# A change to a kernel

A Trainium2 kernel in raw Bass. Each change is traced through the code before it is run; then its result is given, and at the end why.

## The inputs

From the reference program:

~~~python
kernel_name = 'mk_seq_postln_d1_jaxref_r8_ed64c2'
~~~

The reference program's inputs, by name, type and shape:

~~~text
L0_attn_hidden_states: float32 [16, 256, 128]
L0_attn_w_q: float32 [1024, 128]
L0_attn_w_k: float32 [256, 128]
L0_attn_w_v: float32 [256, 128]
L0_attn_w_o: float32 [128, 1024]
L0_attn_w_kgen: float32 [3, 128]
L0_attn_b_kgen: float32 [3]
L0_attn_w_conv: float32 [128, 1, 3]
L0_attn_b_conv: float32 [128]
L0_ffn_wqkv: float32 [2, 128, 1536]
L0_ffn_q_scale: float32 [2, 64]
L0_ffn_k_scale: float32 [2, 64]
L0_ffn_wo: float32 [2, 512, 128]
L0_ffn_ln_g: float32 [2, 128]
L0_ffn_ln_b: float32 [2, 128]
L0_ffn_w1: float32 [2, 128, 682]
L0_ffn_b1: float32 [2, 682]
L0_ffn_w2: float32 [2, 341, 128]
L0_ffn_b2: float32 [2, 128]
~~~

## The kernel

This version passes the check below. Parts that the changes do not touch are left out, as marked.

~~~python
import concourse.bass as bass
from concourse import mybir
from contextlib import ExitStack
import numpy as np
FP32 = mybir.dt.float32
BF16 = mybir.dt.bfloat16
FP32R = mybir.dt.float32r
ALU = mybir.AluOpType
ACT = mybir.ActivationFunctionType
AX = mybir.AxisListType
BATCH, SEQ, DIM = 16, 256, 128
P = 128
TILES = SEQ // P
# ... lines 14 to 18 left out
LAYERS, F_HEADS, F_HD, WINDOW = 2, 8, 64, 64
INNER = F_HEADS * F_HD
F_HID = int(DIM * 4 * 2 / 3)
LN_EPS = 1e-5
PAIR = 2
TURNS = BATCH // PAIR
A_SLOTS = PAIR * TILES
A_STEPS = A_SLOTS * A_KV
E_RING = 8
EXP_LAG, SUM_LAG, NORM_LAG, PV_LAG, OUT_LAG, LN_LAG = 1, 2, 5, 7, 11, 14
F_STEPS = PAIR * TILES
F_ATT_LAG, F_XO_LAG = 1, 2
F_LATE = {"stats": 4, "norm": 5, "residual": 5, "mT": 6, "gates": 6, "mix": 6, "values": 7, "down": 7, "yo": 8, "z": 9}
# ... lines 32 to 40 stand in the diff
        return
    engine.wait_ge(sem, value)
class SharedBanks:
    BEFORE = {"drain2": "drain", "drain": "last", "last": "middle", "middle": "middle", "second": "first", "first": "pre"}
    def __init__(self, order, pre, stride, late, places=None):
        self.order, self.pre, self.stride, self.late = order, pre, stride, late
# ... lines 47 to 56 left out
        return turn in ("drain", "drain2") or turn == "last" and local // (self.stride[kind] // PAIR) >= PAIR
    def before(self, kind, local, turn):
# ... lines 59 to 62 left out
        place, back, shift, at = self.places[own], own - 1, 0, turn
# ... lines 64 to 88 left out
    pre = [("xT", 0), ("gate", 0)] + [(k, m) for g in range(A_KV) for k, per, m in A_PROJECTIONS[g]]
# ... lines 90 to 96 left out
F_PRE = [("hT", 0), ("qk", 0), ("qk", 1), ("qk", 2), ("qk", 3), ("v", 0), ("v", 1), ("qkT", 0), ("qkT", 1), ("hT", 1)]
# ... lines 98 to 115 left out
def build(nc, t):
    ctx = ExitStack()
    with ctx:
        def sb(name, shape, dt=FP32):
            return ctx.enter_context(nc.sbuf_tensor(name, shape, dt))
        def sem(name):
            return ctx.enter_context(nc.semaphore(name))
# ... lines 123 to 161 left out
        xo = [sb(f"xo{r}", [P, DIM]) for r in range(2)]
        wqkv = [sb(f"wqkv{l}", [P, 3 * INNER]) for l in range(LAYERS)]
        wqkv_low = [sb(f"wqkv_low{l}", [P, 3 * INNER], FP32R) for l in range(LAYERS)]
        wqkv_high = [sb(f"wqkv_high{l}", [P, 3 * INNER], FP32R) for l in range(LAYERS)]
        wof = [sb(f"wof{l}", [P, INNER // P, DIM]) for l in range(LAYERS)]
# ... lines 167 to 173 stand in the diff
        qk_scale = [sb(f"qk_scale{l}", [P, 4, F_HD]) for l in range(LAYERS)]
        table = [sb(f"table{l}", [P, TILES, 4, F_HD]) for l in range(LAYERS)]
        mask = sb("mask", [P, TILES, F_KEYS], BF16)
        ident16 = sb("ident16", [P, P], BF16)
        hn = [sb(f"hn{p}", [P, TILES, DIM]) for p in range(PAIR)]
        fhT_high = [sb(f"fhT_high{p}", [P, SEQ], FP32R) for p in range(PAIR)]
# ... lines 180 to 187 left out
        norm2 = sb("norm2", [P, 2, 4 * F_HEADS])
# ... lines 189 to 193 left out
        fE = [probs[:, 4 + r, :].rearrange("p (k a n) -> p k a n", k=2, a=4) for r in range(F_RING)]
# ... lines 195 to 197 left out
        f_rsum = [sb(f"f_rsum{r}", [P, 2, 4]) for r in range(2)]
        foT = [sb(f"foT{r}", [P, INNER // P, P]) for r in range(2)]
        hc = [sb(f"hc{p}", [P, TILES, DIM]) for p in range(PAIR)]
        hT2 = [sb(f"hT2_{p}", [P, SEQ]) for p in range(PAIR)]
        ge = [sb(f"ge{c}", [P, SEQ]) for c in range(F_CHUNKS)]
        uT = [sb(f"uT{p}", [P, F_CHUNKS, SEQ]) for p in range(PAIR)]
        mask32 = uT[1][:, :, :].rearrange("p c n -> p (c n)")[:, 0:TILES * F_KEYS]
        mn = [sb(f"mn{p}", [P, TILES, DIM]) for p in range(PAIR)]
# ... lines 206 to 212 stand in the diff
        mmv = [sb(f"mmv{p}", [P, TILES, 2]) for p in range(PAIR)]
        mrstd = [sb(f"mrstd{p}", [P, 2, TILES]) for p in range(PAIR)]
        zstat = [sb(f"zstat{p}", [P, TILES, 6]) for p in range(PAIR)]
        zmv = [sb(f"zmv{p}", [P, TILES, 2]) for p in range(PAIR)]
        zrstd = [sb(f"zrstd{p}", [P, 2, TILES]) for p in range(PAIR)]
        gate_weights_in, a_weights_in, weights_in = sem("gate_weights_in"), sem("a_weights_in"), sem("weights_in")
        consts_set = sem("consts_set")
        xn_in = [sem(f"xn{p}_in") for p in range(PAIR)]
        xr_in = [sem(f"xr{p}_in") for p in range(PAIR)]
        xo_out = [sem(f"xo{r}_out") for r in range(2)]
        made = {k: sem(f"{k}_made") for k in A_BANKS.stride}
        read = {k: sem(f"{k}_read") for k in A_BANKS.stride}
        wk_ctx_set, gate_exp, gate_step, conv_step, hT_set = (
            sem(n) for n in ("wk_ctx_set", "gate_exp", "gate_step", "conv_step", "hT_set"))
        scored, max_set, sub_done, exp_done, sum_done, coef_step, normed = (
            sem(n) for n in ("scored", "max_set", "sub_done", "exp_done", "sum_done", "coef_step", "normed"))
        wT_made, wT_read, pv_done = sem("wT_made"), sem("wT_read"), sem("pv_done")
        stats_waited, y_step, eps_added, rstd_set, xo_set = sem("stats_waited"), sem("y_step"), sem("eps_added"), sem("rstd_set"), sem("xo_set")
        F_STRIDE = {**F_PREP.stride, **F_FOLLOW.stride, "qkT": 4 * PAIR}
        f_made = {k: sem(f"f_{k}_made") for k in F_STRIDE}
        f_read = {k: sem(f"f_{k}_read") for k in F_STRIDE if k not in ("qk", "gates", "mix", "values")}
        gelu_done, u_done, rotated = sem("gelu_done"), sem("u_done"), sem("rotated")
        f_read.update(gates=gelu_done, mix=u_done, values=u_done, qk=rotated)
        READ_COUNTS = {"gates": (F_CHUNKS, 2), "mix": (F_CHUNKS, 1), "values": (F_CHUNKS, F_CHUNKS)}
        f_o_made, f_o_read = sem("f_o_made"), sem("f_o_read")
        hn_in = [sem(f"hn{p}_in") for p in range(PAIR)]
        res_in = [sem(f"res{p}_in") for p in range(PAIR)]
        mn_in = [sem(f"mn{p}_in") for p in range(PAIR)]
        res1_in = [sem(f"res1_{p}_in") for p in range(PAIR)]
        m_out = [sem(f"m_out{p}") for p in range(PAIR)]
        tables_set, f_consts = sem("tables_set"), sem("f_consts")
# ... lines 244 to 260 stand in the diff
                pre()
            body(0, "first")
            body(1, "middle")
            with engine.Fori(2, TURNS - 1) as i:
                body(i, "middle")
# ... lines 266 to 268 left out
        def f_bank(kind, local, turn):
            if turn == "pre":
                return banks[F_PRE.index((kind, local)) % 4]
            if kind == "qkT":
                return banks[5]
            if kind in F_PREP.stride:
                return banks[2 + F_PREP.bank(kind, local, turn)]
            return banks[6 + F_FOLLOW.bank(kind, local, turn)]
# ... lines 277 to 279 left out
        def f_late(turn, s, kind):
            lag = F_LATE[kind]
            if (s - lag) % TILES or not f_exists(turn, s, lag):
                return None
            return (s - lag) // TILES
        def f_exists(turn, s, lag=0):
            if turn in ("first", "second"):
                return F_STEPS * (turn == "second") + s >= lag
            return turn not in ("drain", "drain2") or F_STEPS * (turn == "drain2") + s < lag
        def both_layers(engine, body, pre=None):
# ... lines 290 to 301 left out
            for it, turn in zip(range(LAYERS * TURNS - 1, LAYERS * TURNS + 2), ("last", "drain", "drain2")):
# ... lines 303 to 305 left out
        def steps(i, turn, beside=None):
# ... lines 307 to 312 left out
        def exists(turn, s, lag=0):
            return not (turn == "first" and s < lag) and not (turn == "drain" and s >= lag)
        def prepares(turn, p, ahead=1):
            return turn not in ("drain", "drain2") and not (turn == "last" and p + ahead >= PAIR)
        def bank_free(pe, shared, read, kind, local, i, turn):
            last = shared.before(kind, local, turn)
            if last:
                kind_before, index, turns_back = last
                step, offset = READ_COUNTS.get(kind_before, (1, 1))
                wait(pe, read[kind_before], step * (shared.stride[kind_before] * (i + turns_back) + index) + offset)
        def layer_weights(l):
            half = F_HD // 2
# ... lines 325 to 331 stand in the diff
                yield w2[l][0:rows, c, :], t["w2"][l, P * c:P * c + rows, :]
                for a in range(2):
                    at = F_HID * a + P * c
                    yield b1[l][0:rows, a, c:c + 1], t["b1"][l, at:at + rows].rearrange("(p a) -> p a", a=1)
            for a, name in enumerate(("q_scale", "k_scale")):
# ... lines 337 to 340 left out
        def _(sp):
# ... lines 342 to 390 left out
            def layers_program():
# ... lines 392 to 414 left out
                def body(it, turn, layer_of):
                    for p in range(PAIR):
# ... lines 417 to 425 left out
                        if prepares(turn, p, 0):
                            layer, b = at(p)
                            wait(sp, f_read["out"], TILES * (c - 1))
                            load(res[p], b, res_in[p], sources[layer])
                        before, four = (p - 1) % PAIR, (p - 4) % PAIR
                        if f_exists(turn, TILES * p, F_XO_LAG):
                            wait(sp, f_read["out"], TILES * (c - 1) + 1)
                            shift_middle(before, 0)
                        if f_exists(turn, TILES * p, F_LATE["yo"]) and layer_of(p - 4) < LAYERS - 1:
                            layer, b = at(p - 4)
                            wait(sp, f_read["down"], c - 3)
                            sp.dma_start(results[layer][:, bass.ds(b, 1), :, :], yo[four][:, :, :]).then_inc(m_out[four], 16)
                        if prepares(turn, p):
                            wait(sp, f_read["v"], TILES * c + 3)
                            shift_values(c + 1, (p + 1) % PAIR, 0)
                        if f_exists(turn, TILES * p + 1, F_XO_LAG):
                            layer, b = at(p - 1)
                            wait(sp, f_read["out"], TILES * c)
                            shift_middle(before, 1)
                            if layer == LAYERS - 1:
                                wait(sp, f_read["down"], c - 3)
                                load(res1[before], b, res1_in[before], x1)
                        if prepares(turn, p):
                            wait(sp, f_read["v"], TILES * c + 4)
# ... lines 450 to 455 left out
                for p in range(PAIR):
                    sp.wait_ge(m_out[p], 16 * LAYERS * TURNS)
            layers_program()
        @block.gpsimd
        def _(pool):
# ... lines 461 to 466 stand in the diff
                pool.memset(hn[p][0:1, 0, DIM // 2:DIM], 0.0).then_inc(f_consts, 1)
                pool.memset(mn[p][0:1, 0, DIM // 2:DIM], 0.0).then_inc(f_consts, 1)
            pool.wait_ge(consts_set, N_CONSTS)
            pool.wait_ge(weights_in, 16 * N_WEIGHTS)
            for l in range(LAYERS):
                for tile in range(TILES):
                    nc.gpsimd.tensor_tensor(out=table[l][:, tile, :, :], in0=rotary[:, tile, :, :], in1=qk_scale[l][:, :, :],
                                            op=ALU.mult).then_inc(tables_set, 1)
# ... lines 475 to 480 left out
            def a_body(i, turn, beside=None):
                for s, slot, p, tile, g in steps(i, turn, beside):
                    if exists(turn, s, NORM_LAG):
# ... lines 484 to 487 left out
                        nc.gpsimd.tensor_tensor(
                            out=e[:, :, :, :], in0=e[:, :, :, :],
                            in1=coef[r][:, 2, A_REP * ng:A_REP * (ng + 1), :].unsqueeze(3).broadcast_to([P, A_REP, CHUNKS, CHUNK]),
                            op=ALU.mult).then_inc(normed, 1)
                    if turn == "first" and s < 3 * LAYERS:
                        split_weights(*divmod(s, 3))
                    if g == (OUT_LAG + 1) % A_KV and exists(turn, s, OUT_LAG + 1):
# ... lines 495 to 498 left out
                        nc.gpsimd.tensor_tensor(out=rstd[r][:, 0:1], in0=mv[r][:, 1:2], in1=eps[:, 0:1], op=ALU.add).then_inc(eps_added, 1)
# ... lines 500 to 503 left out
            stage_a(pool, a_body)
            def layers_program():
                def sums(index, m):
                    pool.wait_ge(rotated, index + 1)
                    wait(pool, f_made["qkT"], index - 3)
# ... lines 509 to 517 stand in the diff
                    pool.wait_ge(rnorm_set, TILES * unit + tile + 1)
                    for m in (2 * tile, 2 * tile + 1):
                        wait(pool, added, 4 * unit + m + 1)
                        nc.gpsimd.tensor_tensor(
                            out=qk[m][:, :, :], in0=qk[m][:, :, :],
                            in1=rnorm[:, F_HEADS * m:F_HEADS * (m + 1)].unsqueeze(2).broadcast_to([P, F_HEADS, F_HD]),
                            op=ALU.mult).then_inc(qk_normed, 1)
                def pre():
# ... lines 526 to 534 left out
                    a_body(TURNS, "drain", beside)
                    pool.wait_ge(weights_split, 3 * LAYERS)
                    pool.wait_ge(wT_made, 2 * A_STEPS * TURNS)
                    for p in range(PAIR):
                        pool.memset(f_kT[p][:, :, 0:F_PAD], 0.0).then_inc(pads_set, 1)
                        pool.memset(f_vs[p][0:WINDOW, 0, :, :], 0.0).then_inc(pads_set, 1)
                def rstd_of(mv2, out, step, done, stats, count):
                    pool.wait_ge(stats, TILES * (count + 1))
                    nc.gpsimd.tensor_tensor(out=out[:, 0, :], in0=mv2[:, :, 1], in1=eps[:, 0:TILES], op=ALU.add).then_inc(step, 1)
                    pool.wait_ge(step, count + 1)
# ... lines 545 to 561 stand in the diff
                        if prepares(turn, p, tile):
                            normalise(unit + tile, 1 - tile)
                        local = f_late(turn, s, "z")
                        if local is not None and layer_of(local) == LAYERS - 1:
                            rstd_of(zmv[local % PAIR], zrstd[local % PAIR], z_eps, z_rstd, z_stats, PAIR * it + local - BATCH * (LAYERS - 1))
# ... lines 567 to 575 stand in the diff
                            rstd_of(mmv[local % PAIR], mrstd[local % PAIR], m_eps, m_rstd, m_stats, PAIR * it + local)
                        if prepares(turn, p):
# ... lines 578 to 585 stand in the diff
        def _(act):
            def x_transposed(i, local, turn, b):
                act.wait_ge(made["xT"], b + 1)
                wait(act, hT_set, b)
                wait(act, wk_ctx_set, b)
                nc.scalar.activation(xT[:, 1:SEQ + 1], banks[6 + A_BANKS.bank("xT", local, turn)][:, 0:SEQ], ACT.Copy,
                                     accum_out=ctx_sum[:, :]).then_inc(read["xT"], 1)
            def gate_exponential(b):
                act.wait_ge(read["gate"], b + 1)
                nc.scalar.activation(gate[:, 1, :], gate[:, 0, :], ACT.Exp, scale=-1.0).then_inc(gate_exp, 1)
            def projected(kind, i, local, turn, m, pb):
                index = A_BANKS.stride[kind] * i + local
                act.wait_ge(made[kind], index + 1)
                bank = banks[6 + A_BANKS.bank(kind, local, turn)]
                if kind == "q":
                    nc.scalar.activation(qT[pb][:, 2 * m:2 * m + 2, :], bank[:, :], ACT.Copy, scale=A_HD ** -0.5).then_inc(read[kind], 1)
# ... lines 602 to 608 left out
                else:
                    nc.scalar.activation(v[pb][:, :, :], bank[:, :], ACT.Copy).then_inc(read[kind], 1)
            def pre():
                act.wait_ge(consts_set, N_CONSTS)
# ... lines 613 to 645 left out
            def layers_program():
# ... lines 647 to 650 left out
                def rounded(it, local, turn):
                    act.wait_ge(f_made["hT"], F_STRIDE["hT"] * it + local + 1)
                    nc.scalar.activation(fhT_high[local % PAIR][:, :], f_bank("hT", local, turn)[:, 0:SEQ], ACT.Copy).then_inc(hT_rounded, 1)
                def values_read(unit, local, tile, turn):
                    par = (local // TILES) % PAIR
                    act.wait_ge(f_made["v"], TILES * unit + tile + 1)
                    wait(act, f_o_made, TILES * (unit - 1))
                    nc.scalar.activation(f_v[par][:, tile, :, :], f_bank("v", local, turn)[:, :].rearrange("p (h d) -> p h d", h=F_HEADS),
                                         ACT.Copy).then_inc(f_read["v"], 1)
                def transposed(unit, local, m, turn):
                    tile, half = divmod(m, 2)
                    par = (local // 4) % PAIR
                    dst = f_kT[par][:, :, F_PAD + P * tile:F_PAD + P * (tile + 1)] if half else f_qT[par][:, :, P * tile:P * (tile + 1)]
                    act.wait_ge(f_made["qkT"], 4 * unit + m + 1)
                    nc.scalar.activation(dst, f_bank("qkT", local, turn)[:, :].rearrange("p (m q) -> p m q", m=4), ACT.Copy).then_inc(f_read["qkT"], 1)
                def pre():
# ... lines 667 to 678 left out
                    a_body(TURNS, "drain", beside)
                    act.wait_ge(f_consts, N_F_CONSTS)
                def gelus(it, local, layer):
                    unit = PAIR * it + local
                    wait(act, u_done, F_CHUNKS * unit)
                    for c, rows in enumerate(F_ROWS):
                        name, col = ("gates", SEQ * c) if c < F_CHUNKS - 1 else ("mix", SEQ)
# ... lines 686 to 697 stand in the diff
                            for k in range(2):
                                act.wait_ge(eT_made, 2 * late + k + 1)
                                wait(act, f_o_made, late)
                                nc.scalar.activation(eT[:, 4 * k:4 * k + 4, :], banks[4 + k][:, :].rearrange("p (h q) -> p h q", h=4),
                                                     ACT.Copy).then_inc(eT_read, 1)
                        if f_exists(turn, s):
                            e = fE[s % F_RING]
                            act.wait_ge(f_sub, n + 1)
                            nc.scalar.activation(e, e, ACT.Exp).then_inc(f_exp, 1)
# ... lines 707 to 710 left out
                        if f_exists(turn, s, F_ATT_LAG):
                            act.wait_ge(f_o_made, late + 1)
                            wait(act, f_made["out"], late - 1)
                            nc.scalar.activation(foT[(s - F_ATT_LAG) % 2][:, :, :], banks[4][:, :].rearrange("p (m q) -> p m q", m=INNER // P),
                                                 ACT.Copy).then_inc(f_o_read, 1)
                        if prepares(turn, p, tile):
# ... lines 717 to 722 stand in the diff
                both_layers(act, body, pre)
            layers_program()
        @block.vector
        def _(dve):
            def gate_weights(b):
                dve.wait_ge(read["xT"], b + 1)
                wait(dve, made["gate"], b)
                nc.vector.tensor_scalar(wk_ctx[:, :], wkgen[:, :], ctx_sum[:, 0:1], None, ALU.mult).then_inc(wk_ctx_set, 1)
            def gate_logit(b, local, turn):
# ... lines 732 to 734 left out
                nc.vector.scalar_tensor_tensor(gate[:, 0, :], banks[6 + A_BANKS.bank("gate", local, turn)][:, 0:KS], 1.0 / SEQ,
                                               bkgen[:, :], ALU.mult, ALU.add).then_inc(read["gate"], 1)
            def convolution(b):
                nc.vector.tensor_scalar(conv[:, 0, :], xT[:, 1:SEQ + 1], wconv[:, 1:2], bconv[:, 0:1],
                                        ALU.mult, ALU.add).then_inc(conv_step, 1)
                dve.wait_ge(conv_step, 3 * b + 1)
                nc.vector.scalar_tensor_tensor(conv[:, 1, :], xT[:, 0:SEQ], wconv[:, 0:1], conv[:, 0, :],
                                               ALU.mult, ALU.add).then_inc(conv_step, 1)
                dve.wait_ge(conv_step, 3 * b + 2)
                nc.vector.scalar_tensor_tensor(conv[:, 2, :], xT[:, 2:SEQ + 2], wconv[:, 2:3], conv[:, 1, :],
                                               ALU.mult, ALU.add).then_inc(conv_step, 1)
            def gated(b):
# ... lines 747 to 751 left out
                nc.vector.tensor_reduce(gate_sum[:, :], gate[:, 3, :], AX.X, ALU.add).then_inc(gate_step, 1)
# ... lines 753 to 795 left out
            def a_body(i, turn, beside=None):
                for s, slot, p, tile, g in steps(i, turn, layer_constants if turn == "first" else beside):
# ... lines 798 to 827 left out
                    if g == OUT_LAG % A_KV and exists(turn, s, OUT_LAG):
# ... lines 829 to 832 left out
                        nc.vector.tensor_tensor(y[r][:, :], banks[6 + A_BANKS.bank("out", at, "middle")][:, 0:DIM],
                                                xr[(at // TILES) % 2][:, at % TILES, :], ALU.add).then_inc(read["out"], 1)
# ... lines 835 to 839 left out
                    if g == LN_LAG % A_KV and exists(turn, s, LN_LAG):
                        at = (s - LN_LAG) // A_KV
                        j, r = A_SLOTS * i + at, at % 2
                        dve.wait_ge(rstd_set, j + 1)
                        wait(dve, xo_out[r], 16 * (2 * i + at // 2))
                        nc.vector.tensor_scalar(xo[r][:, :], y[r][:, :], mv[r][:, 0:1], rstd[r][:, 1:2],
# ... lines 846 to 852 stand in the diff
                    partner = bank[:, :].rearrange("p (h t d) -> p h t d", h=F_HEADS, t=2)[:, :, ::-1, :]
                    def tab(k):
                        return table[layer][:, tile, 2 * kind + k, :].unsqueeze(1).broadcast_to([P, F_HEADS, F_HD])
                    dve.wait_ge(squared, index + 1)
                    wait(dve, added, index - 1)
# ... lines 858 to 870 stand in the diff
                    dve.wait_ge(bn, TILES * (count + 1))
                    dve.sem_inc(stats_waited, 1)
                    for tile in range(TILES):
                        nc.vector.bn_aggr(out[:, tile, :], st[:, tile, :]).then_inc(done, 1)
                def normalised(par, unit):
                    dve.wait_ge(m_rstd, unit + 1)
                    for tile in range(TILES):
# ... lines 878 to 888 stand in the diff
                    nc.vector.scalar_tensor_tensor(uT[par][0:rows, c, :], bank[0:rows, col:col + SEQ],
                                                   b1[layer][0:rows, 0, c:c + 1], ge[c][0:rows, :], ALU.add, ALU.mult).then_inc(u_done, 1)
                def mixed(it, local, layer):
                    unit = PAIR * it + local
                    dve.wait_ge(f_made["mix"], unit + 1)
                    gated_product(F_CHUNKS - 1, f_bank("mix", local, "middle"), 0, local % PAIR, unit, layer)
                def valued(it, local, layer):
                    unit = PAIR * it + local
                    dve.wait_ge(f_made["values"], unit + 1)
                    for c in range(F_CHUNKS - 1):
                        gated_product(c, f_bank("values", local, "middle"), SEQ * c, local % PAIR, unit, layer)
                def finished(it, local, layer):
# ... lines 901 to 910 stand in the diff
                def closed(it, local):
                    par = local % PAIR
                    dve.wait_ge(z_rstd, PAIR * it + local + 1 - BATCH * (LAYERS - 1))
                    wait(dve, m_out[par], 16 * (it + local // PAIR))
                    for tile in range(TILES):
                        ins = nc.vector.tensor_scalar(zo[par][:, tile, :], yo[par][:, tile, :], zmv[par][:, tile, 0:1],
                                                      zrstd[par][:, 1, tile:tile + 1], ALU.subtract, ALU.mult)
                    ins.then_inc(z_set, 1)
                def low_part(it, local, turn):
# ... lines 920 to 932 stand in the diff
                def pre():
                    def beside(s):
                        fill = first_fill(s)
                        if fill and fill[0] == "hT":
# ... lines 937 to 951 stand in the diff
                        n, unit = F_STEPS * it + s, PAIR * it + p
                        def late(kind):
                            return f_late(turn, s, kind)
                        if f_exists(turn, s):
                            e, m = fE[s % F_RING], fmx[s % 2]
                            both = [banks[k][:, :].rearrange("p (a k) -> p a k", a=4) for k in range(2)]
                            dve.wait_ge(f_scored, n + 1)
                            for k in range(2):
                                nc.vector.tensor_reduce(m[:, k, :], both[k], AX.X, ALU.max).then_inc(f_max, 1)
                            wait(dve, eT_made, 2 * (n - F_RING) + 2)
                            for k in range(2):
# ... lines 963 to 970 stand in the diff
                            mixed(it, late("values"), layer_of(late("values")))
                        if late("norm") is not None:
                            normalised(late("norm") % PAIR, PAIR * it + late("norm"))
                        if late("yo") is not None:
# ... lines 975 to 983 stand in the diff
                            valued(it, late("values"), layer_of(late("values")))
                        if late("stats") is not None:
                            local = late("stats")
                            par = local % PAIR
                            dve.wait_ge(mn_in[par], 80 * (it + local // PAIR + 1))
# ... lines 989 to 996 stand in the diff
            layers_program()
        @block.tensor
        def _(pe):
            def transpose_x(i, local, turn, b):
                bank_free(pe, A_BANKS, read, "xT", local, i, turn)
# ... lines 1002 to 1024 left out
            def pre():
                pe.wait_ge(gate_weights_in, 16 * N_GATE_WEIGHTS)
                pe.wait_ge(consts_set, N_CONSTS)
# ... lines 1028 to 1032 left out
            def a_body(i, turn, beside=None):
                for s, slot, p, tile, g in steps(i, turn, beside):
                    late = exists(turn, s, PV_LAG)
# ... lines 1036 to 1096 left out
            def layers_program():
                free = lambda kind, local, it, turn: bank_free(pe, F_PREP if kind in F_PREP.stride else F_FOLLOW, f_read, kind, local, it, turn)
                def prepare(it, kind, local, turn, layer):
                    per = F_PER[kind]
                    unit, par, m = PAIR * it + local // per, (local // per) % PAIR, local % per
# ... lines 1102 to 1105 left out
                    elif (kind, local) in F_PRE[4:]:
                        before, index = F_PRE[F_PRE.index((kind, local)) - 4]
# ... lines 1108 to 1125 left out
                    ins.then_inc(f_made[kind], 1)
                def mlp_fill(kind, it, local, turn, layer):
                    par, unit = local % PAIR, PAIR * it + local
                    bank = f_bank(kind, local, "middle")
                    free(kind, local, it, turn)
                    def hidden(a, c, col):
                        at, rows = F_HID * a + P * c, F_ROWS[c]
                        return nc.tensor.matmul(bank[0:rows, col:col + SEQ], w1[layer][:, at:at + rows], hT2[par][:, :], start=True, stop=True)
                    if kind == "mT":
                        pe.wait_ge(hc_set, unit + 1)
                        for tile in range(TILES):
                            ins = nc.tensor.transpose(bank[:, P * tile:P * (tile + 1)], hc[par][:, tile, :], ident[:, :])
                    if kind == "gates":
                        pe.wait_ge(f_read["mT"], unit + 1)
                        for c in range(F_CHUNKS - 1):
                            ins = hidden(1, c, SEQ * c)
                    if kind == "mix":
                        for a in range(2):
                            ins = hidden(a, F_CHUNKS - 1, SEQ * a)
                    if kind == "values":
                        for c in range(F_CHUNKS - 1):
                            ins = hidden(0, c, SEQ * c)
                    if kind == "down":
# ... lines 1149 to 1154 stand in the diff
                    ins.then_inc(f_made[kind], 1)
                def pre():
                    def beside(s):
                        if s == 0:
                            pe.wait_ge(weights_in, 16 * N_WEIGHTS)
                            pe.wait_ge(weights_split, 3 * LAYERS)
                            pe.wait_ge(sub_done, A_STEPS * TURNS)
# ... lines 1162 to 1164 left out
                    a_body(TURNS, "drain", beside)
                    pe.wait_ge(f_consts, N_F_CONSTS)
                    pe.wait_ge(pads_set, N_PADS)
                    pe.wait_ge(read["out"], BATCH * TILES)
                    for kind in ("v", "qkT", "hT"):
                        pe.wait_ge(f_read[kind], 2)
                def scores(unit, n, p, tile):
                    pe.wait_ge(f_read["qkT"], 4 * unit + 2 * tile + 2)
                    wait(pe, f_sub, n)
# ... lines 1174 to 1176 left out
                    for a in range(4):
                        for w in range(2):
                            at = WINDOW * (TILES * tile + w)
                            for k in range(2):
                                lo = F_HD * k
                                ins = nc.tensor.matmul(banks[k][WINDOW * w:WINDOW * (w + 1), F_KEYS * a:F_KEYS * (a + 1)],
                                                       f_qT[p][lo:lo + F_HD, a, at:at + WINDOW], f_kT[p][lo:lo + F_HD, a, at:at + F_KEYS],
                                                       start=False, stop=(a == 3))
# ... lines 1185 to 1190 stand in the diff
                    for b in range(2):
                        for h in range(4 * b, 4 * b + 4):
                            ins = nc.tensor.transpose(banks[4 + b][:, P * (h % 4):P * (h % 4 + 1)], fE[r][:, h % 2, h // 2, :], ident[:, :])
                        ins.then_inc(eT_made, 1)
                def weighted_values(it, late, local, tile):
                    unit, p = PAIR * it + local, local % PAIR
                    if tile == 0:
                        pe.wait_ge(f_read["v"], TILES * unit + TILES)
                        pe.wait_ge(vs_in[p], 48 * (it + local // PAIR + 1))
                    pe.wait_ge(eT_read, 2 * late + 2)
# ... lines 1201 to 1208 left out
                def output(it, local, turn, layer):
# ... lines 1210 to 1215 left out
                    ins.then_inc(f_made["out"], 1)
                def body(it, turn, layer_of):
                    for s, p, tile in f_steps(turn):
                        n, unit = F_STEPS * it + s, PAIR * it + p
                        late, late_s = n - F_ATT_LAG, s - F_ATT_LAG
# ... lines 1221 to 1257 left out
def rotary_tables():
# ... lines 1259 to 1266 left out
    scale = np.power(base[None, :].astype(np.float64), power[:, None].astype(np.float64))
    scale = np.concatenate([scale, scale], axis=-1)
# ... lines 1269 to 1300 left out
~~~

## The check

Each version is built for the chip and then run in the instruction-level simulator with its race detector on. The run must end, and the outputs must be finite and agree with the reference within bounds. A version can fail by a data race, a semaphore race, a deadlock, NaN or inf, wrong values, a read of memory that it has not written, or a refusal by the build. The simulator fills memory that was never written with NaN and refuses most reads of bytes that still belong to an earlier tile. The race detector takes semaphore waits and drains, with what follows from them, as order. Queue order serves between TensorE's matmuls and transposes, except in the row-tile case below; on another engine it does not order a compute instruction's write after an earlier compute instruction's read, whatever the distance. It also counts as data races, when nothing orders them, two engines on one PSUM bank and 32-partition quadrant, reads included; two matmuls from different row tiles of one tiling mode into one bank and quadrant; and two Pool instructions in which different Q7 cores both read or both write the same 16 partitions, the cores being counted from each operand's start partition. A wait on an engine's compute instruction covers its earlier compute instructions. Most reads of SBUF or PSUM bytes last written under another tensor's name are refused, padding included.

## Change 1, to the kernel above

~~~diff
--- before.py
+++ after.py
@@ -32,9 +32,11 @@
 F_KEYS = 2 * WINDOW
 F_PAD = WINDOW
 F_RING = 4
+F_NORM_ACT = 3
 F_CHUNKS = -(-F_HID // P)
 F_ROWS = [min(P, F_HID - P * c) for c in range(F_CHUNKS)]
 QK_SCALE = 8.0
+NORM_FLOOR = 1e-24
 MASKED = -1e30
 def wait(engine, sem, value):
     if isinstance(value, int) and value <= 0:
@@ -167,7 +169,6 @@
         w1 = [sb(f"w1_{l}", [P, 2 * F_HID]) for l in range(LAYERS)]
         w2 = [sb(f"w2_{l}", [P, F_CHUNKS, DIM]) for l in range(LAYERS)]
         b1 = [sb(f"b1_{l}", [P, 2, F_CHUNKS]) for l in range(LAYERS)]
-        b2 = [sb(f"b2_{l}", [P, DIM]) for l in range(LAYERS)]
         ln_g = [sb(f"ln_g{l}", [P, 1]) for l in range(LAYERS)]
         ln_b = [sb(f"ln_b{l}", [P, 1]) for l in range(LAYERS)]
         rotary = sb("rotary", [P, TILES, 4, F_HD])
@@ -206,7 +207,7 @@
         res = [sb(f"res{p}", [P, TILES, DIM]) for p in range(PAIR)]
         mid = [sb(f"mid{p}", [P, TILES, DIM]) for p in range(PAIR)]
         res1 = [sb(f"res1_{p}", [P, TILES, DIM]) for p in range(PAIR)]
-        resb = [sb(f"resb{p}", [P, 2, TILES, DIM]) for p in range(PAIR)]
+        resb = [sb(f"resb{p}", [P, TILES, DIM]) for p in range(PAIR)]
         yo = [sb(f"yo{p}", [P, TILES, DIM]) for p in range(PAIR)]
         zo = [sb(f"zo{p}", [P, TILES, DIM]) for p in range(PAIR)]
         mstat = [sb(f"mstat{p}", [P, TILES, 6]) for p in range(PAIR)]
@@ -244,17 +245,17 @@
         weights_rounded, weights_split, hT_rounded = sem("weights_rounded"), sem("weights_split"), sem("hT_rounded")
         squared, norm_step, guarded, added, rnorm_set, qk_normed = (
             sem(n) for n in ("squared", "norm_step", "guarded", "added", "rnorm_set", "qk_normed"))
-        f_scored, f_max, f_sub, f_exp, f_sum_set, f_rsum_set, f_normed, eT_made, eT_read = (
-            sem(n) for n in ("f_scored", "f_max", "f_sub", "f_exp", "f_sum_set", "f_rsum_set", "f_normed", "eT_made", "eT_read"))
+        f_scored, f_max, f_sub, f_exp, f_sum_set, f_rsum_set, f_normed, f_divided, eT_made, eT_read = (
+            sem(n) for n in ("f_scored", "f_max", "f_sub", "f_exp", "f_sum_set", "f_rsum_set", "f_normed", "f_divided", "eT_made", "eT_read"))
         vs_in = [sem(f"vs{p}_in") for p in range(PAIR)]
         pads_set = sem("pads_set")
-        m_bn, m_stats, m_eps, m_rstd, hc_set, mid_read, resb_set = (
-            sem(n) for n in ("m_bn", "m_stats", "m_eps", "m_rstd", "hc_set", "mid_read", "resb_set"))
+        m_bn, m_stats, m_eps, m_rstd, hc_set, mid_kept, resb_set = (
+            sem(n) for n in ("m_bn", "m_stats", "m_eps", "m_rstd", "hc_set", "mid_kept", "resb_set"))
         z_bn, z_stats, z_eps, z_rstd, z_set = (sem(n) for n in ("z_bn", "z_stats", "z_eps", "z_rstd", "z_set"))
         block = ctx.enter_context(nc.Block())
         COEF_STEPS = 7
         N_GATE_WEIGHTS, N_A_WEIGHTS, N_WEIGHTS = 5, 4, 2 + LAYERS * (6 + 3 * F_CHUNKS + 6)
-        N_CONSTS, N_F_CONSTS, N_PADS = 5, 6, 4
+        N_CONSTS, N_F_CONSTS, N_PADS = 7, 6, 4
         GATE_STEPS = 3
         def stage_a(engine, body, pre=None):
             if pre:
@@ -325,7 +326,7 @@
             yield wqkv[l][:, :], t["wqkv"][l]
             yield wof[l][:, :, :], t["wof"][l].rearrange("(m p) n -> p m n", p=P)
             yield w1[l][:, :], t["w1"][l]
-            yield b2[l][:, :], t["b2"][l].partition_broadcast(P)
+            yield w2[l][F_ROWS[-1]:F_ROWS[-1] + 1, F_CHUNKS - 1, :], t["b2"][l:l + 1, :]
             yield ln_g[l][:, :], t["ln_g"][l].rearrange("(p a) -> p a", a=1)
             yield ln_b[l][:, :], t["ln_b"][l].rearrange("(p a) -> p a", a=1)
             for c, rows in enumerate(F_ROWS):
@@ -461,6 +462,8 @@
             pool.memset(ones[:, :], 1.0).then_inc(consts_set, 1)
             pool.memset(halves[:, :], -0.5).then_inc(consts_set, 1)
             pool.memset(eps[:, :], LN_EPS).then_inc(consts_set, 1)
+            for p in range(PAIR):
+                pool.memset(uT[p][:, F_CHUNKS - 1, :], 1.0).then_inc(consts_set, 1)
             pool.memset(xT[:, 0:1], 0.0).then_inc(consts_set, 1)
             pool.memset(xT[:, SEQ + 1:SEQ + 2], 0.0).then_inc(consts_set, 1)
             for p in range(PAIR):
@@ -509,9 +512,12 @@
                     nc.gpsimd.tensor_tensor(out=qk[m][:, :, :], in0=on_self[m % 2][:, :, :], in1=on_partner[m % 2][:, :, :],
                                             op=ALU.add).then_inc(added, 1)
                 def inverse_norms(unit, tile):
+                    at = slice(2 * F_HEADS * tile, 2 * F_HEADS * (tile + 1))
+                    pool.wait_ge(consts_set, N_CONSTS)
+                    pool.wait_ge(norm_step, 4 * unit + 2 * tile + 2)
+                    nc.gpsimd.tensor_scalar_max(norm2[:, 1, at], norm2[:, 0, at], NORM_FLOOR).then_inc(guarded, 1)
                     pool.wait_ge(guarded, TILES * unit + tile + 1)
                     wait(pool, qk_normed, 4 * (unit - 1) + 2 * tile + 2)
-                    at = slice(2 * F_HEADS * tile, 2 * F_HEADS * (tile + 1))
                     nc.gpsimd.tensor_tensor(out=rnorm[:, at], in0=norm2[:, 1, at], in1=halves[:, 0:2 * F_HEADS],
                                             op=ALU.pow).then_inc(rnorm_set, 1)
                 def normalise(unit, tile):
@@ -545,17 +551,11 @@
                     nc.gpsimd.tensor_tensor(out=out[:, 1, :], in0=out[:, 0, :], in1=halves[:, 0:TILES], op=ALU.pow).then_inc(done, 1)
                 def residual(it, local, layer):
                     p, unit = local % PAIR, PAIR * it + local
-                    b = unit - BATCH * layer
                     pool.wait_ge(f_read["out"], TILES * unit + TILES)
                     wait(pool, f_read["down"], unit - 1)
-                    nc.gpsimd.tensor_tensor(out=resb[p][:, 0, :, :], in0=mid[p][:, :, :],
-                                            in1=b2[layer][:, :].unsqueeze(1).broadcast_to([P, TILES, DIM]),
-                                            op=ALU.add).then_inc(mid_read, 1)
-                    if layer == LAYERS - 1:
-                        pool.wait_ge(res1_in[p], 16 * (it + local // PAIR + 1 - TURNS * layer))
-                        pool.wait_ge(mid_read, unit + 1)
-                        nc.gpsimd.tensor_tensor(out=resb[p][:, 1, :, :], in0=resb[p][:, 0, :, :], in1=res1[p][:, :, :],
-                                                op=ALU.add).then_inc(resb_set, 1)
+                    pool.wait_ge(res1_in[p], 16 * (it + local // PAIR + 1 - TURNS * layer))
+                    nc.gpsimd.tensor_tensor(out=resb[p][:, :, :], in0=mid[p][:, :, :], in1=res1[p][:, :, :],
+                                            op=ALU.add).then_inc(resb_set, 1)
                 def body(it, turn, layer_of):
                     for s, p, tile in f_steps(turn):
                         n, unit = F_STEPS * it + s, PAIR * it + p
@@ -567,9 +567,10 @@
                         if prepares(turn, p):
                             sums(4 * (unit + 1) + 2 * tile, 2 * tile)
                         if f_exists(turn, s):
-                            e = fE[s % F_RING]
+                            e = fE[s % F_RING].rearrange("p k a n -> p (k a) n")[:, 0:F_HEADS - F_NORM_ACT, :]
+                            inverse = f_rsum[s % 2][:, :, :].rearrange("p k a -> p (k a)")[:, 0:F_HEADS - F_NORM_ACT]
                             pool.wait_ge(f_rsum_set, n + 1)
-                            nc.gpsimd.tensor_tensor(out=e, in0=e, in1=f_rsum[s % 2][:, :, :].unsqueeze(3).broadcast_to([P, 2, 4, F_KEYS]),
+                            nc.gpsimd.tensor_tensor(out=e, in0=e, in1=inverse.unsqueeze(2).broadcast_to([P, F_HEADS - F_NORM_ACT, F_KEYS]),
                                                     op=ALU.mult).then_inc(f_normed, 1)
                         local = f_late(turn, s, "stats")
                         if local is not None:
@@ -578,8 +579,8 @@
                             sums(4 * (unit + 1) + 2 * tile + 1, 2 * tile + 1)
                             inverse_norms(unit + 1, tile)
                         local = f_late(turn, s, "residual")
-                        if local is not None:
-                            residual(it, local, layer_of(local))
+                        if local is not None and layer_of(local) == LAYERS - 1:
+                            residual(it, local, LAYERS - 1)
                 both_layers(pool, body, pre)
             layers_program()
         @block.scalar
@@ -686,12 +687,31 @@
                         act.wait_ge(f_made[name], unit + 1)
                         nc.scalar.activation(ge[c][0:rows, :], f_bank(name, local, "middle")[0:rows, col:col + SEQ],
                                              ACT.Gelu, bias=b1[layer][0:rows, 1, c:c + 1]).then_inc(gelu_done, 1)
+                def hidden_input(it, local, layer):
+                    unit = PAIR * it + local
+                    act.wait_ge(f_made["mT"], unit + 1)
+                    nc.scalar.activation(hT2[local % PAIR][:, :], f_bank("mT", local, "middle")[:, 0:SEQ], ACT.Identity,
+                                         bias=ln_b[layer][:, 0:1], scale=ln_g[layer][:, 0:1]).then_inc(f_read["mT"], 1)
+                def kept(it, local):
+                    p, unit = local % PAIR, PAIR * it + local
+                    act.wait_ge(f_read["out"], TILES * unit + TILES)
+                    wait(act, f_read["down"], unit - 1)
+                    nc.scalar.activation(resb[p][:, :, :], mid[p][:, :, :], ACT.Copy).then_inc(mid_kept, 1)
+                def divided(n, s):
+                    e = fE[s % F_RING]
+                    act.wait_ge(f_rsum_set, n + 1)
+                    for a in range(4 - F_NORM_ACT, 4):
+                        ins = nc.scalar.activation(e[:, 1, a, :], e[:, 1, a, :], ACT.Copy, scale=f_rsum[s % 2][:, 1, a:a + 1])
+                    ins.then_inc(f_divided, 1)
                 def body(it, turn, layer_of):
                     for s, p, tile in f_steps(turn):
                         n, unit = F_STEPS * it + s, PAIR * it + p
                         late = n - F_ATT_LAG
                         if tile == 1 and prepares(turn, p, 2):
                             rounded(it, p + 2, turn)
+                        local = f_late(turn, s, "gates")
+                        if local is not None:
+                            hidden_input(it, local, layer_of(local))
                         if prepares(turn, p):
                             squares(4 * (unit + 1) + 2 * tile, 4 * (p + 1) + 2 * tile, 2 * tile, turn)
                         if f_exists(turn, s, F_ATT_LAG):
@@ -717,6 +737,11 @@
                             transposed(unit + tile, 4 * (p + tile) + 3 - 2 * tile, 3 - 2 * tile, turn)
                         if prepares(turn, p):
                             values_read(unit + 1, TILES * (p + 1) + tile, tile, turn)
+                        if f_exists(turn, s):
+                            divided(n, s)
+                        local = f_late(turn, s, "residual")
+                        if local is not None and layer_of(local) < LAYERS - 1:
+                            kept(it, local)
                         local = f_late(turn, s, "gates")
                         if local is not None:
                             gelus(it, local, layer_of(local))
@@ -846,7 +871,7 @@
                                                 ALU.subtract, ALU.mult).then_inc(xo_set, 1)
             stage_a(dve, a_body, pre)
             def layers_program():
-                def rotate(index, local, m, turn, layer):
+                def rotate(index, before, local, m, turn, layer):
                     tile, kind = divmod(m, 2)
                     bank = f_bank("qk", local, turn)
                     x = bank[:, :].rearrange("p (h d) -> p h d", h=F_HEADS)
@@ -858,13 +883,9 @@
                     nc.vector.tensor_tensor(on_self[m % 2][:, :, :], x, tab(0), ALU.mult)
                     nc.vector.tensor_tensor(on_partner[m % 2][:, :, :].rearrange("p h (t d) -> p h t d", t=2), partner,
                                             tab(1).rearrange("p h (t d) -> p h t d", t=2), ALU.mult).then_inc(rotated, 1)
+                    wait(dve, guarded, TILES * before + tile + 1)
                     nc.vector.tensor_reduce(norm2[:, 0, F_HEADS * m:F_HEADS * (m + 1)],
                                             sq[m % 2][:, :].rearrange("p (h d) -> p h d", h=F_HEADS), AX.X, ALU.add).then_inc(norm_step, 1)
-                def guard(index, unit, tile):
-                    dve.wait_ge(norm_step, index + 1)
-                    wait(dve, rnorm_set, TILES * (unit - 1) + tile + 1)
-                    at = slice(2 * F_HEADS * tile, 2 * F_HEADS * (tile + 1))
-                    nc.vector.tensor_scalar_max(norm2[:, 1, at], norm2[:, 0, at], 1e-24).then_inc(guarded, 1)
                 def stats(x, st, out, bn, done, count):
                     for tile in range(TILES):
                         nc.vector.bn_stats(st[:, tile, :], x[:, tile, :]).then_inc(bn, 1)
@@ -878,11 +899,6 @@
                         ins = nc.vector.tensor_scalar(hc[par][:, tile, :], mn[par][:, tile, :], mmv[par][:, tile, 0:1],
                                                       mrstd[par][:, 1, tile:tile + 1], ALU.subtract, ALU.mult)
                     ins.then_inc(hc_set, 1)
-                def scaled(it, local, layer):
-                    unit = PAIR * it + local
-                    dve.wait_ge(f_made["mT"], unit + 1)
-                    nc.vector.tensor_scalar(hT2[local % PAIR][:, :], f_bank("mT", local, "middle")[:, 0:SEQ], ln_g[layer][:, 0:1],
-                                            ln_b[layer][:, 0:1], ALU.mult, ALU.add).then_inc(f_read["mT"], 1)
                 def gated_product(c, bank, col, par, unit, layer):
                     rows = F_ROWS[c]
                     dve.wait_ge(gelu_done, F_CHUNKS * unit + c + 1)
@@ -901,10 +917,10 @@
                     par, unit, turn_of = local % PAIR, PAIR * it + local, local // PAIR
                     b, last_layer = unit - BATCH * layer, layer == LAYERS - 1
                     dve.wait_ge(f_made["down"], unit + 1)
-                    dve.wait_ge(resb_set if last_layer else mid_read, b + 1 if last_layer else unit + 1)
+                    dve.wait_ge(resb_set if last_layer else mid_kept, b + 1)
                     wait(dve, m_out[par], 16 * (it + turn_of))
                     nc.vector.tensor_tensor(yo[par][:, :, :], f_bank("down", local, "middle")[:, 0:TILES * DIM].rearrange("p (t d) -> p t d", t=TILES),
-                                            resb[par][:, 1 if last_layer else 0, :, :], ALU.add).then_inc(f_read["down"], 1)
+                                            resb[par][:, :, :], ALU.add).then_inc(f_read["down"], 1)
                     if last_layer:
                         dve.wait_ge(f_read["down"], unit + 1)
                         stats(yo[par], zstat[par], zmv[par], z_bn, z_stats, b)
@@ -920,13 +936,16 @@
                     dve.wait_ge(hT_rounded, PAIR * it + local + 1)
                     nc.vector.tensor_tensor(fhT_low[local % PAIR][:, :], f_bank("hT", local, turn)[:, 0:SEQ],
                                             fhT_high[local % PAIR][:, :].bitcast(FP32), ALU.subtract).then_inc(f_read["hT"], 1)
-                def attended(it, s):
+                def attended(it, s, layer_of):
                     at = s - F_XO_LAG
                     j, local = F_STEPS * it + at, at // TILES
                     unit, tile = PAIR * it + local, at % TILES
                     dve.wait_ge(f_made["out"], j + 1)
                     dve.wait_ge(res_in[local % PAIR], 16 * (it + local // PAIR + 1))
-                    wait(dve, mid_read, unit - 1)
+                    if layer_of(local - PAIR) == LAYERS - 1:
+                        wait(dve, resb_set, unit - 1 - BATCH * (LAYERS - 1))
+                    else:
+                        wait(dve, mid_kept, unit - 1)
                     wait(dve, mn_in[local % PAIR], 80 * (it + local // PAIR))
                     nc.vector.tensor_tensor(mid[local % PAIR][:, tile, :], f_bank("out", at, "middle")[:, 0:DIM],
                                             res[local % PAIR][:, tile, :], ALU.add).then_inc(f_read["out"], 1)
@@ -937,15 +956,14 @@
                             low_part(0, fill[1], "pre")
                         if fill and fill[0] == "qk":
                             m = fill[1]
-                            rotate(m, m, m, "pre", 0)
-                            if m % 2 == 1:
-                                guard(m, 0, m // 2)
+                            rotate(m, -1, m, m, "pre", 0)
                     a_body(TURNS, "drain", beside)
                 def exponentials_summed(n, s):
                     dve.wait_ge(f_exp, n + 1)
                     nc.vector.tensor_reduce(f_sum[s % 2][:, :, :], fE[s % F_RING], AX.X, ALU.add).then_inc(f_sum_set, 1)
                     dve.wait_ge(f_sum_set, n + 1)
                     wait(dve, f_normed, n - 1)
+                    wait(dve, f_divided, n - 1)
                     nc.vector.reciprocal(f_rsum[s % 2][:, :, :], f_sum[s % 2][:, :, :]).then_inc(f_rsum_set, 1)
                 def body(it, turn, layer_of):
                     for s, p, tile in f_steps(turn):
@@ -963,8 +981,6 @@
                                 dve.wait_ge(f_max, 2 * n + k + 1)
                                 ins = nc.vector.tensor_tensor(e[:, k, :, :], both[k], m[:, k, :].unsqueeze(2).broadcast_to([P, 4, F_KEYS]), ALU.subtract)
                             ins.then_inc(f_sub, 1)
-                        if late("gates") is not None:
-                            scaled(it, late("gates"), layer_of(late("gates")))
                         if tile == 1 and prepares(turn, p, 2):
                             low_part(it, p + 2, turn)
                         if late("values") is not None:
@@ -975,9 +991,9 @@
                             finished(it, late("yo"), layer_of(late("yo")))
                         if prepares(turn, p):
                             at = 2 * tile
-                            rotate(4 * (unit + 1) + at, 4 * (p + 1) + at, at, turn, layer_of(p + 1))
+                            rotate(4 * (unit + 1) + at, unit, 4 * (p + 1) + at, at, turn, layer_of(p + 1))
                         if f_exists(turn, s, F_XO_LAG):
-                            attended(it, s)
+                            attended(it, s, layer_of)
                         if f_exists(turn, s):
                             exponentials_summed(n, s)
                         if late("values") is not None:
@@ -989,8 +1005,7 @@
                             stats(mn[par], mstat[par], mmv[par], m_bn, m_stats, PAIR * it + local)
                         if prepares(turn, p):
                             at = 2 * tile + 1
-                            rotate(4 * (unit + 1) + at, 4 * (p + 1) + at, at, turn, layer_of(p + 1))
-                            guard(4 * (unit + 1) + at, unit + 1, tile)
+                            rotate(4 * (unit + 1) + at, unit, 4 * (p + 1) + at, at, turn, layer_of(p + 1))
                         if late("z") is not None and layer_of(late("z")) == LAYERS - 1:
                             closed(it, late("z"))
                 both_layers(dve, body, pre)
@@ -1149,6 +1164,7 @@
                         pe.wait_ge(u_done, F_CHUNKS * (unit + 1))
                         for tile in range(TILES):
                             for c, rows in enumerate(F_ROWS):
+                                rows += c == F_CHUNKS - 1
                                 ins = nc.tensor.matmul(bank[:, DIM * tile:DIM * (tile + 1)],
                                                        uT[par][0:rows, c, P * tile:P * (tile + 1)], w2[layer][0:rows, c, :],
                                                        start=(c == 0), stop=(c == F_CHUNKS - 1))
@@ -1185,6 +1201,7 @@
                     ins.then_inc(f_scored, 1)
                 def weights_transposed(late, r, unit, tile):
                     pe.wait_ge(f_normed, late + 1)
+                    pe.wait_ge(f_divided, late + 1)
                     wait(pe, f_o_read, late)
                     if unit is not None:
                         wait(pe, f_read["qkT"], 4 * unit + 2 * tile + 2)
~~~

### Trace

1. The diff, hunk by hunk.
- Constants `F_NORM_ACT = 3` and `NORM_FLOOR = 1e-24`.
- Tile `b2` goes. `resb` loses its second plane. Semaphores `f_divided` and `mid_kept` arrive and `mid_read` goes. `N_CONSTS` becomes 7.
- b2 is loaded into one row of `w2[l]`, and `uT[p]` chunk 2 is memset to 1.0.
- `inverse_norms` on Pool takes over the maximum from the Vector `guard`.
- `residual` on Pool runs only for the last layer. ACT gets `kept` for the other layer.
- Pool divides 5 heads, and ACT `divided` takes 3.
- `scaled` on Vector becomes `hidden_input` on ACT, writing `hT2`.
- Vector `rotate` gets a `guarded` wait, `attended` chooses its semaphore by layer, and the reciprocal waits for `f_divided`.
- PE contracts one more row in `down` and waits for `f_divided`.

2. Bias row. F_HID = int(341.33) = 341, so F_CHUNKS = 3 and F_ROWS = [128, 128, 85]. The DMA writes `w2[l][85:86, 2, :]`, shape [1, 128], from `t["b2"][l:l + 1, :]`, also [1, 128]. The w2 loads write rows 0:85 of chunk 2, so nothing overlaps. One load replaces one, so N_WEIGHTS keeps its count. `rows += c == F_CHUNKS - 1` gives K = 86 for the last chunk only, starting at partition 0. `gated_product` writes `uT[par][0:rows, c, :]` with rows = 85, so row 85 keeps 1.0 for every unit.

3. Does the alias `mask32` destroy the ones? It covers flat columns 0:TILES*F_KEYS = 0:256 of uT[1], which is chunk 0. Chunk 2 is columns 512:768. The bytes are disjoint. The memsets precede all PE work through `pe.wait_ge(consts_set, N_CONSTS)`. Printed consts memsets are ones, halves, eps, two uT and two xT: 7, matching the constant. The first DVE product waits on PE and so comes after the memset.

4. Norms, read after write. Pool waits `norm_step >= 4*unit + 2*tile + 2`. For unit 0 tile 0 that is 2, met by m = 0 and 1. For unit 3 tile 1 it is 16, met by all four of unit 3. The maximum increments `guarded` to 2*unit+tile+1 and the pow waits for exactly that.

5. Norms, write after read. Pool rewrites `norm2[:, 1, at]`, which its own pow read one unit ago. Queue order would not serve. `normalise(unit + tile, 1 - tile)` waits for `rnorm_set`: step (p, 0) waits for (unit, 1), and step (p-1, 1) waited for (unit, 0). `inverse_norms(unit + 1, tile)` comes after the matching one in both cases. On Vector, `rotate(..., unit, ...)` rewrites `norm2[:, 0]` and waits `guarded >= 2*unit+tile+1`, the maximum of the unit before. In `pre`, before = -1 gives -1 or 0 and the wait is skipped rightly. The same wait orders Vector's write after its own earlier write, since Pool had waited for `norm_step`. Pool issued that maximum a whole unit earlier, so no cycle forms.

6. Division split. Flattened (k a) 0:5 is k=0, a=0..3 and k=1, a=0. ACT handles k=1, a=1..3. All eight heads are covered once. The scale is `f_rsum[s % 2][:, 1, a:a + 1]`, [P, 1]; the Trainium skill page on ScalarE activation LUTs lets scale be a per-partition pointer operand. ACT waits `f_rsum_set >= n+1`, which implies the sum has read the exponentials. `f_divided` rises once per step, on the last activation, which covers the two before it. PE waits `late + 1` of both. DVE rewrites `f_rsum[s % 2]` after both reach n-1, which is step n-2 done. `fE` is reused after `eT_made` of n-4, behind PE's waits.

7. Can `divided` stall the ring? ACT(n) needs DVE's reciprocal(n), which needs `f_exp` n+1, issued earlier by ACT in the same step. PE transposes n-1 in step n, and ACT's division n-1 stands in step n-1. This closes.

8. `resb` and `mid`. Layer 0: `kept` increments `mid_kept` once per unit, 0..15, and `finished` waits b+1 = unit+1. Last layer: `resb_set` rises once per unit from 16, and b+1 matches. Both writers wait `f_read["down"] >= unit-1`, which is `finished(unit-2)`, the last reader of that `resb[p]`. At unit 16 Pool overwrites what ACT wrote at 14, and `finished(14)` lies between. `attended` rewrites `mid` of unit-2: unit 16 and 17 take `mid_kept` 15 and 16; unit 18 takes `resb_set >= 1`, which is unit 16. At unit 0 the value is -1 and is skipped. `kept(u-2)` stands in ACT step 2u+1, and `attended(u)` begins in step 2u+2, so there is no cycle. `res1` reload still waits for `down` c-3, which implies the residual of two units ago.

9. `hidden_input`. out = ln_g*x + ln_b, the same affine. `hT2[par]` was last read by PE's gates, mix and values of unit-2; values(u-2) is in step 2u+3, and ACT waits for `f_made["mT"]` of u, step 2u+6, which covers it. ln_g and ln_b are in, because PE waited for `weights_in` before that. `f_read["mT"]` still rises once per unit, now after ACT's read of the bank, and PE uses it before gates and for bank reuse.

10. `scaled` also gave Vector a wait on mT. Does anything lean on it? `normalised(u)` rewrites `hc[par]`, which PE's mT(u-2) read. In the same step s = 2u+5, `mixed` of local (s-7)/2 = u-1 runs first and waits for `f_made["mix"]` of u-1, a later PE instruction than mT(u-2). The order survives.

11. Could ACT's early wait on mT deadlock? ACT in step 2u+6 waits for mT(u) before its eT copies, and PE's `weighted_values` waits for those through `eT_read`. mT itself needs `hc_set` from DVE step 2u+5. If PE issued mT after `weighted_values` in that step, the two would block. The order within PE's `body`, lines 1221 to 1257, is left out; no printed line shows that cycle. The old `scaled` stood directly after the score subtraction, which is compatible with an early mT.

12. Legality. Pool's maximum and its 5-head multiply touch SBUF only. ACT reads PSUM and writes SBUF. The rearranged `fE` slice is contiguous. Space shrinks.

13. Weighing. No printed access lacks its wait, and the arithmetic stays the same up to rounding. The riskiest new access is ACT's `hidden_input`: its data side is closed by `act.wait_ge(f_made["mT"], unit + 1)`, and its place in the queue leaves a modest deadlock risk resting on unprinted lines. The forecast is a pass.

Verdict before the run: it passes the check (chance of passing: 82 in 100).

### Result

The version passed the check. It also gave the right result on a Trainium2 chip.

## Why change 1 passed

A near version failed with a data race:

~~~text
RaceCondition: Serialization hazard (Pool instruction with Q7 core 4 writing SBUF partitions 64-79 then Pool instruction with Q7 core 0 writing SBUF partitions 64-79): the earlier instruction is Pool instruction #7 and engine Pool is only synchronized with Pool instructions through #4 when the current instruction issues; two Q7 cores both reading, or both writing, the same 16 SBUF partitions at the same time can corrupt data and hang the Pool engine (seen on trn2 hardware). Make the Pool engine wait for the earlier instruction's completion before it issues the current one.
Earlier instruction:
[cut]
~~~

From that version to this one:

~~~diff
--- before.py
+++ after.py
@@ -464,5 +464,5 @@
             pool.memset(eps[:, :], LN_EPS).then_inc(consts_set, 1)
             for p in range(PAIR):
-                pool.memset(uT[p][WINDOW:P, F_CHUNKS - 1, :], 1.0).then_inc(consts_set, 1)
+                pool.memset(uT[p][:, F_CHUNKS - 1, :], 1.0).then_inc(consts_set, 1)
             pool.memset(xT[:, 0:1], 0.0).then_inc(consts_set, 1)
             pool.memset(xT[:, SEQ + 1:SEQ + 2], 0.0).then_inc(consts_set, 1)
~~~

The easiest place to break was the fill of 1.0 that gives the bias row its factor. Only row 85 of chunk 2 needs it, so a fill of the upper half would also serve the arithmetic: `pool.memset(uT[p][WINDOW:P, F_CHUNKS - 1, :], 1.0)`. That operand starts at partition 64. The Q7 cores are counted from the operand's start, so core 0 writes partitions 64-79. A neighbouring memset that starts at partition 0 has core 4 on the same 16 partitions, and no wait stands between them.

The near version's message says this: core 4 writing 64-79, then core 0 writing 64-79, with Pool synchronized only through #4 while the earlier instruction is #7. The printed part of the message does not name the operands. Likely the earlier one is a full-height memset such as `eps` and the later one a half-height `uT` fill.

The passing line, `pool.memset(uT[p][:, F_CHUNKS - 1, :], 1.0)`, starts at partition 0. The neighbouring fills of `ones`, `halves`, `eps` and `xT` do too, so each core stays on its own partitions. `gated_product` later writes only rows 0:85 of that chunk, so row 85 keeps 1.0. The deciding rule comes from the check's text and the message; the hazard is real on trn2. This version also ran correctly on a chip.

The trace in hindsight. The forecast was right, but the riskiest place was only partly examined. Steps 2 and 3 settled row 85, the alias and the count of 7, and never compared the start partitions of neighbouring Pool memsets.

Step 8 is false at "still waits for `down` c-3, which implies the residual of two units ago". The neighbouring waits show c is the current unit. The reload is for unit c-1, its buffer was last used by c-3, and `down` >= c-3 covers only units through c-4. The protection is `wait(sp, f_read["out"], TILES * c)`: it follows `attended` of c-1, which waited for `resb_set` of c-3.

Step 11 rested on the left-out PE body; the pass settles its deadlock doubt.

To carry over. When a change adds a Pool memset or other Pool compute instruction on a partition slice, compare its start partition with those of its unsynchronized Pool neighbours: where both read or both write the same 16 partitions, a different start puts different Q7 cores on them.
